# A change to a kernel

A Trainium2 kernel in raw Bass. Each change is traced through the code before it is run; then its result is given, and at the end why.

## The inputs

From the reference program:

~~~python
kernel_name = 'mk_metaformer_d4_conv_nhwc384_r4_c60a18'
~~~

The reference program's inputs, by name, type and shape:

~~~text
x: float32 [16, 16, 16, 96]
L0_conv_Wqkv: float32 [96, 288]
L0_conv_bqkv: float32 [288]
L0_conv_Wm: float32 [96, 96]
L0_conv_bm: float32 [96]
L0_conv_rel_table: float32 [49, 3]
L0_ffn_W1: float32 [384, 96]
L0_ffn_b1: float32 [384]
L0_ffn_W2: float32 [96, 384]
L0_ffn_b2: float32 [96]
L1_conv_w_qkv: float32 [96, 288]
L1_conv_w_out: float32 [96, 96]
L1_conv_b_out: float32 [96]
L1_ffn_gate_w: float32 [96, 4]
L1_ffn_gate_b: float32 [4]
L1_ffn_w1: float32 [4, 96, 384]
L1_ffn_b1: float32 [4, 384]
L1_ffn_w2: float32 [4, 384, 96]
L1_ffn_b2: float32 [4, 96]
L2_conv_w_pw1: float32 [96, 192]
L2_conv_star_scale: float32 [1]
L2_conv_star_bias: float32 [1]
L2_conv_w1: float32 [2, 8, 24, 24]
L2_conv_b1: float32 [2, 8, 24]
L2_conv_w2: float32 [2, 8, 24, 24]
L2_conv_b2: float32 [2, 8, 24]
L2_conv_w_pw2: float32 [192, 96]
L2_ffn_gate_w: float32 [96, 4]
L2_ffn_gate_b: float32 [4]
L2_ffn_w1: float32 [4, 96, 384]
L2_ffn_b1: float32 [4, 384]
L2_ffn_w2: float32 [4, 384, 96]
L2_ffn_b2: float32 [4, 96]
L3_conv_pwconv1_w: float32 [96, 192]
L3_conv_act1_scale: float32 [1]
L3_conv_act1_bias: float32 [1]
L3_conv_fc1_w: float32 [96, 24]
L3_conv_mlp_scale: float32 [1]
L3_conv_mlp_bias: float32 [1]
L3_conv_fc2_w: float32 [24, 768]
L3_conv_complex_weights: float32 [14, 8, 4, 2]
L3_conv_pwconv2_w: float32 [192, 96]
L3_ffn_gate_w: float32 [96, 4]
L3_ffn_gate_b: float32 [4]
L3_ffn_w1: float32 [4, 96, 384]
L3_ffn_b1: float32 [4, 384]
L3_ffn_w2: float32 [4, 384, 96]
L3_ffn_b2: float32 [4, 96]
~~~

## The kernel

This version passes the check below. Parts that the changes do not touch are left out, as marked.

~~~python
import numpy as np
import concourse.bass as bass
from concourse import mybir
from contextlib import ExitStack
F32 = mybir.dt.float32
F32R = mybir.dt.float32r
ALU = mybir.AluOpType
ACT = mybir.ActivationFunctionType
AX = mybir.AxisListType
P = 128
IMGS, HW, C = 16, 16, 96
TOK = IMGS * HW * HW
TILES = TOK // P
GT = 4
GROUPS = TILES // GT
# ... lines 16 to 18 left out
HID, EXP = 384, 4
# ... lines 20 to 22 left out
WF = HW // 2 + 1
FR = HW * WF
HF = HW * HW // 4
NF = 4
# ... lines 27 to 36 left out
def program(nc, a, out):
    ctx = ExitStack()
    with ctx:
        def sb(name, shape, dt=F32):
            return ctx.enter_context(nc.sbuf_tensor(name, shape, dt))
        def sem(name):
            return ctx.enter_context(nc.semaphore(name))
        PS = ctx.enter_context(nc.psum_tensor("PS", [P, 8, 512], F32))
# ... lines 45 to 50 stand in the diff
        stats = sb("stats", [P, FT, 6])
        msum = sb("msum", [P, FT])
        mdif = sb("mdif", [P, FT])
# ... lines 54 to 77 left out
        PT = sb("PT", [P, HEADS, GTOK])
# ... lines 79 to 116 left out
        H = [sb(f"H{i}", [P, CK, GTOK]) for i in range(2)]
# ... lines 118 to 128 left out
        FDFT = sb("FDFT", [P, 2, 2 * FR])
# ... lines 130 to 136 left out
        SBc = [sb(f"SBc{i}", [P, 2]) for i in range(2)]
# ... lines 138 to 140 left out
        hflat = [H[i][:, :, :].rearrange("p a b -> p (a b)") for i in range(2)]
        WID = (2 * P, MED)
        R, HH = ([hflat[0][:, o:o + GT * w].rearrange("p (t m) -> p t m", t=GT) for w in WID] for o in (0, 1024))
        XP = [hflat[0][:, o:o + 1152].rearrange("p (q i f) -> p q i f", q=4, i=2) for o in (2048, 3200)]
        O1 = hflat[0][:, 4352:4352 + 1152].rearrange("p (q n) -> p q n", q=4)
        Z = hflat[1][:, 4608:4608 + 1152].rearrange("p (q n) -> p q n", q=4)
        CL = hflat[1][:, 0:1152].rearrange("p (q n) -> p q n", q=4)
# ... lines 148 to 154 stand in the diff
        PA = [hflat[1][:, o:o + HEADS * GTOK].rearrange("p (h t) -> p h t", h=HEADS) for o in (3072, 4608)]
        kT = hflat[0][:, 4608:4608 + HEADS * GTOK].rearrange("p (h t) -> p h t", h=HEADS)
        Y1 = [hflat[1][:, o:o + CH * FT * P].rearrange("p (c n) -> p c n", c=CH) for o in (0, CH * FT * P)]
        FX = hflat[0][:, CH * FT * P:CH * FT * P + FT * C].rearrange("p (t c) -> p t c", t=FT)
        FT_BANKS = (slice(0, 2), slice(5, 7))
        YH = hflat[0][:, 0:CH * FT * P].rearrange("p (c n) -> p c n", c=CH)
        EH = hflat[0][0:49, 0:16 * P].rearrange("p (j n) -> p j n", j=16)
        cwx = sb("cwx", [112, 2 * NF])
        RB = sb("RB", [112, 3, 2 * HF])
        CW = Y2[0:NF].rearrange("p t c -> p (t c)")[:, 0:8 * HF]
        CWS = sb("CWS", [P, 8 * HF], F32R)
# ... lines 166 to 177 left out
        RTm = sb("RTm", [C, 2, 2, NF])
        RT = [sb(f"RT{i}", [P, 4, C], F32R) for i in range(2)]
# ... lines 180 to 187 left out
        xu = [sem(f"x_updated{i}") for i in range(8)]
# ... lines 189 to 201 left out
        h_pe, r_a, sq_a, h_v, dft_pe, xf_a, m1_pe, o1_a, m2_pe, z_a = (
            sem(n) for n in ("h_pe", "r_a", "sq_a", "h_v", "dft_pe", "xf_a", "m1_pe", "o1_a", "m2_pe", "z_a"))
        c_v, zx_p, o_v, pp_pe, ps_a, id_pe = (sem(n) for n in ("c_v", "zx_p", "o_v", "pp_pe", "ps_a", "id_pe"))
        cw_pe, cw_a, w_pe, prod_v, y_p, pool_v, f1_pe, rt_a, rt_v, f2_pe, rt_pe, rt_x, le_a = (
            sem(n) for n in ("cw_pe", "cw_a", "w_pe", "prod_v", "y_p", "pool_v", "f1_pe", "rt_a", "rt_v", "f2_pe",
                             "rt_pe", "rt_x", "le_a"))
        cw_v, rt_h, sq_v = sem("cw_v"), sem("rt_h"), sem("sq_v")
        stored, rt_m, gb_p, pad_v = (sem(n) for n in ("stored", "rt_m", "gb_p", "pad_v"))
        block = ctx.enter_context(nc.Block())
        EW, MW = (4, 14, 18), 8
        UB = (0, 1, 2, 3, 6, 0, 1, 2, 3, 6, 0, 1)
# ... lines 213 to 219 stand in the diff
        def xg(g):
            return X[:, ds(g * (GT * C), GT * C)]
        def walk(eng, body, first, lo, hi, last):
# ... lines 223 to 229 left out
        def has(g, n, least=0, most=GROUPS - 1):
            return not isinstance(g, int) or least <= g + n <= most
        def after(eng, s, value):
            if not (isinstance(value, int) and value <= 0):
                eng.wait_ge(s, value)
# ... lines 235 to 244 left out
        PREPS = {0: 7, 2: 9, 3: 9, 4: 9, 5: 9, 6: 9, 7: 7}
# ... lines 246 to 345 left out
        def _(pool):
# ... lines 347 to 350 left out
            def normalise(m, eps, n, have, part, x, xn, turned, done):
# ... lines 352 to 357 left out
                pool.tensor_tensor(m2[:, 0:n], stats[:, 0:n, 2], stats[:, 0:n, 5], ALU.add).then_inc(part, 1)
# ... lines 359 to 361 left out
                pool.tensor_scalar(m2[:, 0:n], m2[:, 0:n], 1.0 / C, eps, ALU.mult, ALU.add).then_inc(part, 1)
                pool.wait_ge(part, 6 * m + 2)
                pool.tensor_tensor(ve[:, 0:n], mdif[:, 0:n], quarter[:, 0:n], ALU.mult).then_inc(part, 1)
                after(pool, turned, m)
                pool.tensor_tensor(xn, x, rows(mean), ALU.subtract).then_inc(part, 1)
                pool.wait_ge(part, 6 * m + 3)
                pool.tensor_tensor(ve[:, 0:n], ve[:, 0:n], m2[:, 0:n], ALU.add).then_inc(part, 1)
# ... lines 369 to 371 left out
                pool.tensor_tensor(xn, xn, rows(rs), ALU.mult).then_inc(done, 1)
            def prep(phase, k, n):
# ... lines 374 to 380 left out
            def moe(phase, k, e):
                def body(g, p):
                    b, n = 8 * e + g, 3 * (8 * e + g)
                    if has(g, 3, 2, PREPS[phase]):
                        prep(phase, k, g + 3)
                    if has(g, 0):
                        pool.wait_ge(gate_v, NGV * b + NGV)
                        after(pool, xu[phase], g)
                        pool.tensor_tensor(GB, G[:].unsqueeze(3).to_broadcast([P, GT, EXP, C]),
                                           B2[e][:].unsqueeze(1).to_broadcast([P, GT, EXP, C]), ALU.mult).then_inc(gb_p, 1)
                        pool.wait_ge(gb_p, n + 1)
                        pool.tensor_tensor(GB[:, :, 0:2, :], GB[:, :, 0:2, :], GB[:, :, 2:4, :], ALU.add).then_inc(gb_p, 1)
                        pool.wait_ge(gb_p, n + 2)
                        pool.tensor_tensor(GB[:, :, 0, :], GB[:, :, 0, :], GB[:, :, 1, :], ALU.add).then_inc(gb_p, 1)
                    if has(g, 1):
                        pool.wait_ge(gate_v, NGV * (b + 1) + 4)
                        pool.tensor_tensor(ex[:, :, :].rearrange("p t e -> p (t e)"), euler[:],
                                           dl[:, :, :].rearrange("p t e -> p (t e)"), ALU.pow).then_inc(gexp_p, 1)
                    if has(g, 0):
                        pool.wait_ge(gb_p, n + 3)
                        pool.wait_ge(comb_v, 4 * b + 4)
                        x = xg(g).rearrange("p (t c) -> p t c", t=GT)
                        pool.tensor_tensor(x, x, GB[:, :, 0, :], ALU.add).then_inc(xu[phase], 1)
                moe_walk(pool, body)
            def mixer2(g, p):
                if has(g, 3, 2, PREPS[4]):
                    prep(4, 3, g + 3)
                if has(g, 0):
                    for j in range(4):
                        pool.wait_ge(z_a, 4 * g + j + 1)
                        after(pool, o_v, 4 * g)
# ... lines 412 to 428 stand in the diff
                ins = pool.memset(PA[i], 0.0)
            ins.then_inc(ms_p, 1)
            for i in range(2):
# ... lines 432 to 439 left out
            prep(2, 1, 0)
# ... lines 441 to 449 left out
        def _(act):
            with nc.allow_non_contiguous_dma(reason="small weights"):
                act.dma_start(ident[:], a["k_ident"]).then_inc(watt, 16)
# ... lines 453 to 464 left out
            def prep_hi(m, p, ups=None):
                act.wait_ge(tp_pe, m + 1)
                if ups is None:
                    after(act, xt_used, m - 1)
                else:
                    act.wait_ge(up_pe, ups)
                act.activation(XH[p][0:C, :], TB, ACT.Copy).then_inc(hi_a, 1)
# ... lines 472 to 475 left out
            def attention(phase, ka):
                bs = 32 if ka == 0 else 64
                def body(g, p):
# ... lines 479 to 481 left out
                    if has(g, 0) and ka == 1:
                        after(act, pv_pe, n)
                        for h in range(2):
                            act.wait_ge(ptp_pe, 3 * g + h + 1)
                            act.activation(PT[:, h, :], bank(h), ACT.Copy).then_inc(pt_a, 1)
# ... lines 487 to 493 left out
                    if has(g, 2):
                        act.wait_ge(q_pe, n + 3)
                        after(act, s_pe, n + 2)
                        act.activation(qT[0:C, :], bank(0, 512, C), ACT.Copy, scale=QSCALE).then_inc(q_a, 1)
# ... lines 498 to 505 left out
                    if has(g, 1):
                        act.wait_ge(xt_used, m + 2)
                        act.activation(V[:].rearrange("p t c -> p (t c)"), bank(2, GT * C), ACT.Copy).then_inc(v_a, 1)
# ... lines 509 to 514 left out
            for q in range(-1, FG):
                if 0 <= q + 1 < FG:
                    for j in range(6):
# ... lines 518 to 520 left out
                        act.activation(Y1[(q + 1) % 2][:, c, u * 3 * P:(u + 1) * 3 * P], bank(j % 3, 3 * P), ACT.Identity,
                                       bias=b1c[:, c:c + 1]).then_inc(y1_a, 1)
                if q + 2 < FG:
                    ffn_hi(q + 2)
                if 0 <= q + 1 < FG:
                    for c in range(CH):
                        act.wait_ge(cl_v, 3 * (q + 1) + c + 1)
                        after(act, fd_pe, 2 * (q + 1))
                        act.activation(YH[:, c, :], Y1[(q + 1) % 2][:, c, :], ACT.Gelu, scale=qs[:, 0:1]).then_inc(ge_a, 1)
# ... lines 530 to 532 left out
            def moe(phase, k, e):
                def gelus(b, p, lo, hi):
                    for c in range(lo, hi):
                        act.wait_ge(up_pe, CK * b + c + 1)
                        after(act, dn_pe, 4 * b - 4)
                        act.activation(H[p][:, c, :], bank(UB[c]), ACT.Gelu, bias=B1[e][:, c:c + 1]).then_inc(gelu_a, 1)
                def body(g, p):
                    if has(g, 1):
                        gelus(8 * e + g + 1, 1 - p, 0, 3)
                    if has(g, 2, 2, PREPS[phase]):
                        prep_hi(8 * k + g + 2, p, CK * (8 * e + g + 1))
                    if has(g, 1):
                        gelus(8 * e + g + 1, 1 - p, 3, CK)
                moe_walk(act, body)
            def mix_relu(kc, k, g):
                s = 8 * kc + g + 1
                if kc == 0:
                    after(act, h_v, 2 * s)
                act.wait_ge(h_pe, s + 1)
                for i in range(2):
                    if i == 1:
                        act.wait_ge(xt_used, 8 * k + g + 2)
# ... lines 555 to 595 stand in the diff
                if has(g, 0):
                    for j in range(4):
                        act.wait_ge(m1_pe, 4 * g + j + 1)
                        after(act, m2_pe, 4 * g)
                        act.activation(O1[:, j, :], bank(B1B[j], 2 * FR), ACT.Relu, bias=BB[0][:, j:j + 1]).then_inc(o1_a, 1)
# ... lines 601 to 614 stand in the diff
            def routing_relu(i):
                act.wait_ge(f1_pe, i + 1)
                act.activation(hr[:], TB[0:24, 0:2], ACT.Relu, scale=1.0 / (HW * HW)).then_inc(rt_a, 1)
                act.wait_ge(rt_a, 2 * i + 1)
                act.activation(hq[:], hr[:], ACT.Square).then_inc(rt_a, 1)
            def routing_exp(i):
                act.wait_ge(rt_v, 5 * i + 3)
                act.activation(le[:], lg[:], ACT.Exp).then_inc(le_a, 1)
            def routing_hi(i, p):
                act.wait_ge(rt_pe, i + 1)
# ... lines 625 to 635 stand in the diff
                routing_exp(i)
                routing_hi(i, i)
            def mixer3(g, p):
                if has(g, 1, 2):
# ... lines 640 to 657 stand in the diff
        def _(dve):
            for i in range(3):
                dve.memset(GBr[i][:, EXP:], 0.0)
            dve.memset(raw[C:P, :], 0.0).then_inc(ms_v, 1)
            def halves(hi, lo, src, count):
                dve.tensor_copy(hi, src).then_inc(split_v, 1)
                dve.wait_ge(split_v, count + 1)
                dve.tensor_tensor(lo, src, hi.bitcast(F32), ALU.subtract).then_inc(split_v, 1)
            def prep_stats(m, n, prev, this):
                if isinstance(n, int) and n >= GROUPS:
                    dve.wait_ge(this, n - GROUPS + 1)
                    n = n - GROUPS
                elif isinstance(prev, tuple):
                    dve.wait_ge(*prev)
                else:
                    dve.wait_ge(prev, n + 1)
                after(dve, xn_p, m)
                for t in range(GT):
                    ins = dve.bn_stats(stats[:, t, :], xt(n, t))
                ins.then_inc(st_v, 1)
            def prep_lo(m, p, pool=None):
                dve.wait_ge(hi_a, m + 1)
                dve.tensor_tensor(XL[p][0:C, :], TB, XH[p][0:C, :].bitcast(F32), ALU.subtract).then_inc(lo_v, 1)
                if pool is not None:
                    after(dve, f1_pe, pool - 1)
                    dve.tensor_reduce(pl[:, p, :], TB.rearrange("p (i n) -> p i n", i=2), AX.X, ALU.add).then_inc(pool_v, 1)
# ... lines 684 to 699 left out
            def attention(phase, ka, prev):
# ... lines 701 to 706 left out
                def body(g, p):
                    n, m = 8 * ka + g, 8 * ka + g
                    prep = has(g, 3, 2, PREPS[phase])
                    if prep:
                        prep_stats(m + 3, g + 3, prev, upd)
                    if has(g, 1) and ka == 0:
                        dve.wait_ge(s_pe, n + 2)
                        after(dve, tr_v, g + 1)
                        dve.tensor_tensor(sct, scores(0).rearrange("p u t h j -> p (u t) h j"),
                                          BI[:].unsqueeze(1).to_broadcast([P, GT, HEADS, bs]), ALU.add).then_inc(sc_r, 1)
# ... lines 717 to 844 left out
            def zero_rows(e, buffers):
                dve.wait_ge(dn_pe, 4 * GROUPS * (e + 1))
                for b in buffers:
                    ins = dve.memset(b[C:P], 0.0)
                ins.then_inc(pad_v, 1)
# ... lines 850 to 923 left out
            def gating_head(b, m, b_layer):
                dve.wait_ge(xt_used, m + 1)
                dve.tensor_tensor(gs[:], GP.rearrange("p (t e) -> p t e", t=GT),
                                  GBr[b_layer][:].unsqueeze(1).to_broadcast([P, GT, 2 * EXP]), ALU.add).then_inc(gate_v, 1)
                dve.wait_ge(gate_v, NGV * b + 1)
                sc = gs[:, :, 0:EXP]
                dve.tensor_tensor(sc, sc, gs[:, :, EXP:], ALU.add).then_inc(gate_v, 1)
# ... lines 931 to 933 left out
                dve.tensor_tensor(dl[:], sc, smx[:].unsqueeze(2).to_broadcast([P, GT, EXP]), ALU.subtract).then_inc(gate_v, 1)
            def gating_tail(b):
# ... lines 936 to 940 left out
                dve.tensor_reduce(s0[:], ex[:], AX.X, ALU.add).then_inc(gate_v, 1)
# ... lines 942 to 946 left out
                dve.tensor_tensor(cg[:], cg[:], ce[:], ALU.add).then_inc(gate_v, 1)
                dve.wait_ge(gate_v, NGV * b + 7)
                dve.tensor_reduce(rk[:], cg[:], AX.X, ALU.add).then_inc(gate_v, 1)
                dve.wait_ge(gate_v, NGV * b + 8)
                dve.scalar_tensor_tensor(me[:], rk[:], 2.0, ex[:], ALU.is_lt, ALU.mult).then_inc(gate_v, 1)
                dve.wait_ge(gate_v, NGV * b + 9)
                dve.tensor_reduce(s1[:], me[:], AX.X, ALU.add).then_inc(gate_v, 1)
                dve.wait_ge(gate_v, NGV * b + 10)
                dve.scalar_tensor_tensor(s1[:], s0[:], 1e-9, s1[:], ALU.mult, ALU.add).then_inc(gate_v, 1)
# ... lines 956 to 958 left out
                dve.tensor_tensor(G[:], me[:], s0[:].unsqueeze(2).to_broadcast([P, GT, EXP]), ALU.mult).then_inc(gate_v, 1)
# ... lines 960 to 970 left out
            def moe(phase, k, e, pool_next=False):
                def body(g, p):
                    b, m = 8 * e + g, 8 * k + g
                    if has(g, 3, 2, PREPS[phase]):
                        prep_stats(m + 3, g + 3, xu[phase - 1], xu[phase])
                    if has(g, 2, 2, PREPS[phase]):
                        prep_lo(m + 2, p, g + 2 - GROUPS if pool_next and isinstance(g, int) and g + 2 >= GROUPS else None)
                    if has(g, 0):
                        for t in range(2):
                            combine(b, g, t)
                    if has(g, 1):
                        gating_head(b + 1, m + 1, e)
                    if has(g, 0):
                        for t in range(2, GT):
                            combine(b, g, t)
                    if has(g, 1):
# ... lines 987 to 1008 stand in the diff
            def mixer2(g, p):
                m = 24 + g
                prep = has(g, 2, 2, PREPS[4])
# ... lines 1012 to 1018 stand in the diff
                    after(dve, pp_pe, 2 * g)
                    for j in range(4):
                        c, h = j // 2, j % 2
                        if j == 2 and has(g, -1):
                            mix_x(0, g - 1, xu[4])
                        dve.wait_ge(z_a, 4 * g + j + 1)
                        dve.tensor_scalar(CL[:, j, :], Z[:, j, :], LAMBDA, -LAMBDA, ALU.min, ALU.max).then_inc(c_v, 1)
                        dve.wait_ge(c_v, 4 * g + j + 1)
                        dve.wait_ge(zx_p, 4 * g + j + 1)
                        for r in range(2):
                            ins = dve.tensor_tensor(OU[64 * h:64 * h + 64, c, :, r * FR:(r + 1) * FR],
                                                    ZX[64 * r:64 * r + 64, j, :].rearrange("p (i f) -> p i f", i=2),
                                                    CL[64 * r:64 * r + 64, j, :].rearrange("p (i f) -> p i f", i=2), ALU.subtract)
                        ins.then_inc(o_v, 1)
                if has(g, -1) and not has(g, 0):
                    mix_x(0, g - 1, xu[4])
                if isinstance(g, int) and g == 5:
                    expert_weights(2)
# ... lines 1037 to 1045 stand in the diff
                dve.wait_ge(rt_v, 5 * i + 2)
                dve.tensor_tensor(lg[:], L, lmx[:].unsqueeze(1).to_broadcast([C, NF, 2, 2]), ALU.subtract).then_inc(rt_v, 1)
            def routing_norm(i):
                dve.wait_ge(le_a, i + 1)
                dve.tensor_reduce(lsum[:], le[:].rearrange("p f c i -> p c i f"), AX.X, ALU.add).then_inc(rt_v, 1)
                dve.wait_ge(rt_v, 5 * i + 4)
                dve.reciprocal(lrc[:], lsum[:]).then_inc(rt_v, 1)
                dve.wait_ge(rt_v, 5 * i + 5)
                after(dve, rt_pe, i)
                dve.tensor_tensor(RTm[:].rearrange("p c i f -> p f c i"), le[:],
# ... lines 1056 to 1062 stand in the diff
                ins = dve.tensor_copy(CWS[row:row + NF, :], CW[:])
            ins.then_inc(cw_v, 1)
# ... lines 1065 to 1071 stand in the diff
                m = 40 + g
                prep = has(g, 2, 2, PREPS[6])
                def products(order):
# ... lines 1075 to 1105 stand in the diff
        def _(pe):
            def three(o, wh, wl, xh, xl):
                pe.matmul(o, wh, xh, start=True, stop=False)
                pe.matmul(o, wh, xl, start=False, stop=False)
                return pe.matmul(o, wl, xh, start=False, stop=True)
            def prep_turn(m, windows=False, extra=None):
                pe.wait_ge(xn_p, m + 1)
                after(pe, lo_v, m)
                if extra:
                    after(pe, *extra)
                for t in range(GT):
                    o = TB[:, t * P:(t + 1) * P]
                    if windows:
                        o = o.rearrange("p (h r c) -> p r h c", h=2, r=8)
                    ins = pe.transpose(o, XN[:, t, :], ident[:])
                ins.then_inc(tp_pe, 1)
            def weight_sums():
                pe.wait_ge(wt_v, 3)
                pe.matmul(PS[:, 3, 0:FG], onesf[0:C, :], gsum[0:C, 0:FG], start=True, stop=True)
                pe.matmul(PS[:, 4, 0:FG], onesf[:], gsum2[:, 0:FG], start=True, stop=True).then_inc(wt_pe, 1)
# ... lines 1126 to 1132 left out
            def ffn_up(q, j):
# ... lines 1134 to 1139 left out
                pe.matmul(bank(j % 3, 3 * P), w, FL[:, us], start=False, stop=True).then_inc(fu_pe, 1)
            def attention(phase, ka):
                wh, wl = WAh[ka], WAl[ka]
                bs = 32 if ka == 0 else 64
                def body(g, p):
                    n, m = 8 * ka + g, 8 * ka + g
                    more = has(g, 1)
                    if ka == 0 and isinstance(g, int) and g == GROUPS - 1:
                        pe.wait_ge(q_a, GROUPS)
                        pe.wait_ge(k_a, GROUPS)
# ... lines 1150 to 1152 left out
                    if more:
                        pe.wait_ge(q_a, n + 2)
                        pe.wait_ge(k_a, n + 2)
                        for t in range(GT):
                            for w in range(P // bs):
                                rows, ts = slice(w * bs, (w + 1) * bs), slice(t * P + w * bs, t * P + (w + 1) * bs)
# ... lines 1159 to 1168 left out
                    if has(g, 0):
# ... lines 1170 to 1174 left out
                        weights = PT if ka == 1 else PA[p]
# ... lines 1176 to 1191 left out
                    if more:
                        xh, xl = XH[1 - p], XL[1 - p]
                        for t in range(GT):
                            ts = slice(t * P, (t + 1) * P)
# ... lines 1196 to 1272 left out
            def moe(phase, k, e, busy):
# ... lines 1274 to 1287 left out
                def gate(b, p):
                    after(pe, gate_v, NGV * b - NGV + 1)
                    for t in range(GT):
                        ts, o = slice(t * P, (t + 1) * P), 2 * t * EXP
# ... lines 1292 to 1294 left out
                def down(b, g, p, t):
                    Y = bank(4 + t % 2, EXP * C)
                    if t == 0:
                        if isinstance(g, int) and g == 0:
                            pe.wait_ge(xu[phase - 1], GROUPS)
# ... lines 1300 to 1337 left out
            def mix_h(kc, k, g, p):
                m = 8 * k + g
                pe.wait_ge(lo_v, m + 2)
                for t in range(GT):
                    ts = slice(t * P, (t + 1) * P)
                    ins = three(PS[:, HB[kc][t // 2], (t % 2) * WID[kc]:(t % 2 + 1) * WID[kc]], XH[1 - p][0:C, ts], XL[1 - p][0:C, ts],
                                PWh[kc][:], PWl[kc][:])
                    if t == 1:
                        ins.then_inc(h_pe, 1)
                ins.then_inc(xt_used, 1)
            def mix_dft(kc, g, images=BY_IMAGE):
                s = 8 * kc + g + 1
# ... lines 1350 to 1361 stand in the diff
                        ins.then_inc(dft_pe, 1)
# ... lines 1363 to 1372 stand in the diff
                    if kc == 1:
                        pe.wait_ge(y_p, 4 * g + 2 * i + 2)
# ... lines 1375 to 1383 stand in the diff
                s = 8 * kc + g
                pe.wait_ge(ps_a, 2 * s + 2)
                for kk in range(2):
                    o = bank(IB[kc], GT * C).rearrange("p (i k c) -> p k i c", i=2, k=2)[:, kk]
                    for n in range(3 - kc):
                        if kc == 0:
                            w, x = GDFT[:, n, kk * P:(kk + 1) * P], PSs[:, :, n * C:(n + 1) * C]
                        else:
                            w, x = GD3[:, n * (1 + kk), :], PF3[:, :, n * C:(n + 1) * C]
                        ins = pe.matmul(o, w, x, start=n == 0, stop=n == 2 - kc)
                ins.then_inc(id_pe, 1)
            def block_mlp(w, src, banks, done, g=0):
                for j in range(4):
                    if banks[j] == IB[0] and w == 0:
                        after(pe, o_v, 4 * g - 1)
                    pe.matmul(bank(banks[j], 2 * FR), BW[w][:, j, :], src[:, j], start=True, stop=True).then_inc(done, 1)
            def mixer2(g, p):
# ... lines 1401 to 1405 left out
                if has(g, 0):
                    pe.wait_ge(xf_a, 4 * g + 4)
                    block_mlp(0, XP[p].rearrange("p q i f -> p q (i f)"), B1B, m1_pe, g)
                if has(g, -1):
                    if has(g, 1):
                        pe.wait_ge(r_a, 2 * (g + 1) + 1)
                    pe.wait_ge(o_v, 4 * g)
                    mix_channels(0, g - 1)
                if has(g, 0):
                    if has(g, 1):
                        pe.wait_ge(r_a, 2 * (g + 1) + 2)
# ... lines 1417 to 1419 left out
                if has(g, -1):
                    if not has(g, 0):
                        pe.wait_ge(xu[4], GROUPS - 1)
                    mix_tokens(0, g - 1)
                if has(g, 1):
                    mix_dft(0, g)
            pe.wait_ge(xu[3], GROUPS)
            pe.wait_ge(split_v, 14)
            mixer_walk(pe, mixer2, GROUPS)
            pe.wait_ge(split_v, 18)
            moe(5, 4, 1, IB[0])
# ... lines 1431 to 1437 stand in the diff
            def route_logits(i):
                pe.wait_ge(rt_v, 5 * i + 1)
                for f in range(NF):
                    for c in range(2):
                        n = 16 + (f * 2 + c) * 2
                        w = f * MED + c * C
                        ins = pe.matmul(TB[:, n:n + 2], fc2[:, w:w + C], hh[:], start=True, stop=True)
                ins.then_inc(f2_pe, 1)
# ... lines 1446 to 1452 stand in the diff
                route_in(i, i)
                route_logits(i)
# ... lines 1455 to 1496 stand in the diff
    col = np.arange(32)
    same = ((i[:, None] % 32) // 16 == col[None, :] // 16).astype(np.float64)
    k["k_bm0"], k["k_bm1"] = same, (same - 1) * BIG
# ... lines 1500 to 1570 left out
~~~

## The check

Each version is built for the chip and then run in the instruction-level simulator with its race detector on. The run must end, and the outputs must be finite and agree with the reference within bounds. A version can fail by a data race, a semaphore race, a deadlock, NaN or inf, wrong values, a read of memory that it has not written, or a refusal by the build. The simulator fills memory that was never written with NaN and refuses most reads of bytes that still belong to an earlier tile.

## Change 1, to the kernel above

~~~diff
--- before.py
+++ after.py
@@ -45,6 +45,7 @@
         def bank(i, n=512, rows=P):
             return PS[0:rows, i, 0:n]
         TB = bank(7, 512, C)
+        RTB = bank(3, 4 * C, NF)
         GP = PS[:, 4, EXP * C:EXP * C + GT * 2 * EXP]
         X = sb("X", [P, TILES * C])
         ident = sb("ident", [P, P])
@@ -148,7 +149,7 @@
         ZX = hflat[1][:, 1152:2304].rearrange("p (q n) -> p q n", q=4)
         XF = [hflat[0][0:C, o:o + 1024].rearrange("p (c r i f) -> p c r i f", c=2, r=2, i=2) for o in (2048, 3200)]
         HA = hflat[0][:, 4352:4352 + GT * MED].rearrange("p (t m) -> p t m", t=GT)
-        OF = hflat[1][:, 2304:2304 + 1024].rearrange("p (c i n) -> p c i n", c=2, i=2)
+        OF = [hflat[1][:, o:o + 1024].rearrange("p (c i n) -> p c i n", c=2, i=2) for o in (2304, 3840)]
         PF3 = hflat[1][:, 3456:3456 + 384].rearrange("p (i n) -> p i n", i=2)
         OU = hflat[1][:, 2304:2304 + 1152].rearrange("p (c i n) -> p c i n", c=2, i=2)
         PSs = hflat[1][:, 3456:3456 + 576].rearrange("p (i n) -> p i n", i=2)
@@ -213,7 +214,8 @@
         NGV = 13
         NWFFT = 6 + 2 + 4 + 5 + 2 * (8 + 4) + 5
         BY_IMAGE = (0, 2, 1, 3)
-        DB, PB, IB = ((0, 4, 6, 5), (6, 0, 4, 2)), ((5, 1), (6, 4)), (3, 5)
+        DB, PB, IB = (0, 4, 6, 5), (5, 1), (3, 2)
+        WB, SB3, PB3, CWB = (0, 1, 0, 1), (6, 4), 5, (0, 1, 2, 6)
         HB, B1B, B2B = ((1, 2), (4, 5)), (3, 0, 6, 4), (0, 6, 2, 1)
         def xt(g, t):
             return X[:, ds(g * (GT * C) + t * C, C)]
@@ -412,17 +414,22 @@
                         pool.tensor_tensor(ZX[:, j, :], Z[:, j, :], XP[p][:, j, :, :].rearrange("p i f -> p (i f)"), ALU.add)\
                             .then_inc(zx_p, 1)
             def mixer3(g, p):
-                if has(g, 0):
-                    for n, j in enumerate(BY_IMAGE):
+                def sums(order):
+                    for n in order:
+                        j = BY_IMAGE[n]
                         pool.wait_ge(prod_v, 2 * (4 * g + n) + 2)
-                        pool.wait_ge(pp_pe, 16 + 2 * g)
-                        o = OF[0:C, j // 2, j % 2, :].rearrange("p (e r n) -> p e r n", e=2, r=2)
+                        pool.wait_ge(pp_pe, 14 + 2 * g)
+                        o = OF[p][0:C, j // 2, j % 2, :].rearrange("p (e r n) -> p e r n", e=2, r=2)
                         for r in range(2):
                             ins = pool.tensor_tensor(o[:, :, r, :], MA[:, j, r, :].rearrange("p (e n) -> p e n", e=2),
                                                      MB[:, j, 1 - r, :].rearrange("p (e n) -> p e n", e=2), ALU.add)
                         ins.then_inc(y_p, 1)
+                if has(g, 0):
+                    sums((0, 1))
                 if has(g, 3, 2, PREPS[6]):
                     prep(6, 5, g + 3)
+                if has(g, 0):
+                    sums((2, 3))
             prep(0, 0, 0)
             prep(0, 0, 1)
             for i in range(2):
@@ -555,41 +562,38 @@
                     ts = slice(2 * i, 2 * i + 2)
                     act.activation(R[kc][:, ts, :], bank(HB[kc][i], 2 * WID[kc]).rearrange("p (t m) -> p t m", t=2), ACT.Relu)\
                        .then_inc(r_a, 1)
-                    if kc == 1:
-                        act.wait_ge(r_a, 2 * s + i + 1)
-                        act.activation(R[kc][:, ts, :], R[kc][:, ts, :], ACT.Square).then_inc(sq_a, 1)
-                        act.wait_ge(sq_a, 4 * g + 4 + 2 * i + 1)
-                        after(act, h_v, 2 * s)
-                        act.activation(HH[kc][:, ts, :], R[kc][:, ts, :], ACT.Identity, bias=SBc[kc][:, 1:2],
-                                       scale=SBc[kc][:, 0:1]).then_inc(sq_a, 1)
-            def mix_spectrum(kc, g, p, order=(0, 1, 2, 3)):
-                s = 8 * kc + g + 1
-                for n in order:
-                    j = BY_IMAGE[n]
+            def mix_star(g, i):
+                ts = slice(2 * i, 2 * i + 2)
+                act.wait_ge(r_a, 2 * (8 + g + 1) + i + 1)
+                act.activation(R[1][:, ts, :], R[1][:, ts, :], ACT.Square).then_inc(sq_a, 1)
+                act.wait_ge(sq_a, 4 * g + 4 + 2 * i + 1)
+                after(act, h_v, 2 * (8 + g + 1))
+                act.activation(HH[1][:, ts, :], R[1][:, ts, :], ACT.Identity, bias=SBc[1][:, 1:2], scale=SBc[1][:, 0:1])\
+                   .then_inc(sq_a, 1)
+            def mix_spectrum(g, p):
+                for n, j in enumerate(BY_IMAGE):
                     c, i = j // 2, j % 2
-                    act.wait_ge(dft_pe, 4 * s + n + 1)
-                    if kc == 0:
-                        after(act, zx_p, 4 * g)
-                    else:
-                        after(act, prod_v, 8 * g)
-                    if kc == 0:
-                        for h in range(2):
-                            for r in range(2):
-                                ins = act.activation(XP[1 - p][64 * r:64 * r + 64, 2 * c + h, i, :],
-                                                     PS[64 * h:64 * h + 64, DB[kc][j], r * FR:(r + 1) * FR], ACT.Copy)
-                        ins.then_inc(xf_a, 1)
-                    else:
-                        act.activation(XF[1 - p][:, c, :, i, :],
-                                       bank(DB[kc][j], 4 * HF, C).rearrange("p (r f) -> p r f", r=2), ACT.Copy).then_inc(xf_a, 1)
-            def mix_out(kc, g):
-                s = 8 * kc + g
+                    act.wait_ge(dft_pe, 4 * g + 4 + n + 1)
+                    after(act, zx_p, 4 * g)
+                    for h in range(2):
+                        for r in range(2):
+                            ins = act.activation(XP[1 - p][64 * r:64 * r + 64, 2 * c + h, i, :],
+                                                 PS[64 * h:64 * h + 64, DB[j], r * FR:(r + 1) * FR], ACT.Copy)
+                    ins.then_inc(xf_a, 1)
+            def mix_image(g, p, i):
+                act.wait_ge(dft_pe, 4 * (8 + g + 1) + 2 * i + 2)
+                after(act, prod_v, 8 * g)
+                act.activation(XF[1 - p][:, :, :, i, :], bank(SB3[i], 512, C).rearrange("p (c r f) -> p c r f", c=2, r=2), ACT.Copy)\
+                   .then_inc(xf_a, 2)
+            def mix_out(g):
                 for i in range(2):
-                    act.wait_ge(pp_pe, 2 * s + i + 1)
-                    after(act, id_pe, s)
-                    if kc == 0:
-                        act.activation(PSs[0:C, i, :], bank(PB[kc][i], 3 * C, C), ACT.Copy).then_inc(ps_a, 1)
-                    else:
-                        act.activation(PF3[:, i, :], bank(PB[kc][i], 2 * C), ACT.Copy).then_inc(ps_a, 1)
+                    act.wait_ge(pp_pe, 2 * g + i + 1)
+                    after(act, id_pe, g)
+                    act.activation(PSs[0:C, i, :], bank(PB[i], 3 * C, C), ACT.Copy).then_inc(ps_a, 1)
+            def mix_images_out(g):
+                act.wait_ge(pp_pe, 16 + 2 * g + 2)
+                act.wait_ge(id_pe, 8 + g)
+                act.activation(PF3, PS[:, PB3, 0:4 * C].rearrange("p (i n) -> p i n", i=2), ACT.Copy).then_inc(ps_a, 2)
             def mixer2(g, p):
                 if has(g, 1):
                     mix_relu(0, 3, g)
@@ -601,14 +605,14 @@
                 if has(g, 2, 2, PREPS[4]):
                     prep_hi(24 + g + 2, p)
                 if has(g, -1):
-                    mix_out(0, g - 1)
+                    mix_out(g - 1)
                 if has(g, 0):
                     for j in range(4):
                         act.wait_ge(m2_pe, 4 * g + j + 1)
                         after(act, o_v, 4 * g)
                         act.activation(Z[:, j, :], bank(B2B[j], 2 * FR), ACT.Identity, bias=BB[1][:, j:j + 1]).then_inc(z_a, 1)
                 if has(g, 1):
-                    mix_spectrum(0, g, p)
+                    mix_spectrum(g, p)
             moe(3, 2, 0)
             mixer_walk(act, mixer2, GROUPS)
             moe(5, 4, 1)
@@ -625,11 +629,11 @@
                 after(act, w_pe, 4 * (i - 1))
                 for row in (0, 64):
                     ins = act.activation(RT[p][row:row + NF, :, :].rearrange("p q c -> p (q c)"),
-                                         TB[0:NF, 128:128 + 4 * C], ACT.Copy)
+                                         RTB, ACT.Copy)
                 ins.then_inc(rt_h, 1)
             for j in range(4):
                 act.wait_ge(cw_pe, j + 1)
-                act.activation(CW[:, 2 * j * HF:2 * (j + 1) * HF], bank(j, 2 * HF, NF), ACT.Copy,
+                act.activation(CW[:, 2 * j * HF:2 * (j + 1) * HF], bank(CWB[j], 2 * HF, NF), ACT.Copy,
                                scale=-1.0 if j == 3 else 1.0).then_inc(cw_a, 1)
             for i in range(2):
                 routing_relu(i)
@@ -640,18 +644,21 @@
                     routing_exp(g + 1)
                 if has(g, 1):
                     mix_relu(1, 5, g)
+                    mix_star(g, 0)
+                if has(g, 2, 2, PREPS[6]):
+                    prep_hi(40 + g + 2, p)
+                if has(g, -1):
+                    mix_images_out(g - 1)
+                if has(g, 1):
+                    mix_star(g, 1)
                 if has(g, 1, 2):
                     routing_hi(g + 1, 1 - p)
-                if has(g, -1):
-                    mix_out(1, g - 1)
-                if has(g, 2, 2, PREPS[6]):
-                    prep_hi(40 + g + 2, p)
                 if has(g, 1):
-                    mix_spectrum(1, g, p, (0, 1))
+                    mix_image(g, p, 0)
                 if has(g, 2, 2):
                     routing_relu(g + 2)
                 if has(g, 1):
-                    mix_spectrum(1, g, p, (2, 3))
+                    mix_image(g, p, 1)
             mixer_walk(act, mixer3, GROUPS)
             moe(7, 6, 2)
         @block.vector
@@ -987,22 +994,22 @@
                         gating_tail(b + 1)
                 moe_walk(dve, body)
             moe(3, 2, 0)
-            def mix_h(kc, g):
-                s = 8 * kc + g + 1
-                after(dve, dft_pe, 4 * s)
+            def mix_h(g):
+                after(dve, dft_pe, 4 * g + 4)
                 for i in range(2):
                     ts = slice(2 * i, 2 * i + 2)
-                    if kc == 1:
-                        dve.wait_ge(sq_a, 4 * g + 4 + 2 * i + 2)
-                        dve.tensor_tensor(HA[:, 2 * i, :], HH[1][:, 2 * i, :], HH[1][:, 2 * i + 1, :], ALU.add)
-                        dve.tensor_tensor(HA[:, 2 * i + 1, :], HH[1][:, 2 * i, :], HH[1][:, 2 * i + 1, :], ALU.subtract)\
-                           .then_inc(h_v, 1)
-                    if kc == 0:
-                        dve.wait_ge(r_a, 2 * s + i + 1)
-                        dve.tensor_tensor(R[kc][:, ts, :], R[kc][:, ts, :], R[kc][:, ts, :], ALU.mult).then_inc(sq_v, 1)
-                        dve.wait_ge(sq_v, 2 * s + i + 1)
-                        dve.tensor_scalar(HH[0][:, ts, :], R[0][:, ts, :], SBc[0][:, 0:1], SBc[0][:, 1:2], ALU.mult, ALU.add)\
-                           .then_inc(h_v, 1)
+                    dve.wait_ge(r_a, 2 * g + 2 + i + 1)
+                    dve.tensor_tensor(R[0][:, ts, :], R[0][:, ts, :], R[0][:, ts, :], ALU.mult).then_inc(sq_v, 1)
+                    dve.wait_ge(sq_v, 2 * g + 2 + i + 1)
+                    dve.tensor_scalar(HH[0][:, ts, :], R[0][:, ts, :], SBc[0][:, 0:1], SBc[0][:, 1:2], ALU.mult, ALU.add)\
+                       .then_inc(h_v, 1)
+            def mix_halves(g, i):
+                s = 8 + g + 1
+                dve.wait_ge(dft_pe, 4 * s)
+                dve.wait_ge(sq_a, 4 * g + 4 + 2 * i + 2)
+                upper, lower = HH[1][:, 2 * i, :], HH[1][:, 2 * i + 1, :]
+                dve.tensor_tensor(HA[:, 2 * i, :], upper, lower, ALU.add)
+                dve.tensor_tensor(HA[:, 2 * i + 1, :], upper, lower, ALU.subtract).then_inc(h_v, 1)
             def mix_x(kc, g, upd):
                 dve.wait_ge(id_pe, 8 * kc + g + 1)
                 dve.tensor_tensor(xg(g), xg(g), bank(IB[kc], GT * C), ALU.add).then_inc(upd, 1)
@@ -1012,7 +1019,7 @@
                 if has(g, 3, 2, PREPS[4]):
                     prep_stats(m + 3, g + 3, xu[3], xu[4])
                 if has(g, 1):
-                    mix_h(0, g)
+                    mix_h(g)
                 if prep:
                     prep_lo(m + 2, p)
                 if has(g, 0):
@@ -1037,9 +1044,10 @@
             zero_rows(0, [PSs])
             mixer_walk(dve, mixer2, GROUPS)
             moe(5, 4, 1, pool_next=True)
-            def routing(i):
+            def routing_star(i):
                 dve.wait_ge(rt_a, 2 * i + 2)
                 dve.tensor_scalar(hh[:], hq[:], msb[:, 0:1], msb[:, 1:2], ALU.mult, ALU.add).then_inc(rt_v, 1)
+            def routing_max(i):
                 dve.wait_ge(f2_pe, i + 1)
                 L = TB[:, 16:16 + 4 * NF].rearrange("p (f c i) -> p f c i", f=NF, c=2)
                 dve.tensor_reduce(lmx[:], L.rearrange("p f c i -> p c i f"), AX.X, ALU.max).then_inc(rt_v, 1)
@@ -1056,7 +1064,7 @@
                                   lrc[:].unsqueeze(1).to_broadcast([C, NF, 2, 2]), ALU.mult).then_inc(rt_m, 1)
             def routing_out(i, p):
                 dve.wait_ge(rt_h, i + 1)
-                dve.tensor_tensor(RT[p][32:32 + NF, :, :].rearrange("p q c -> p (q c)"), TB[0:NF, 128:128 + 4 * C],
+                dve.tensor_tensor(RT[p][32:32 + NF, :, :].rearrange("p q c -> p (q c)"), RTB,
                                   RT[p][0:NF, :, :].rearrange("p q c -> p (q c)").bitcast(F32), ALU.subtract).then_inc(rt_x, 1)
             dve.wait_ge(cw_a, 4)
             for row in (0, 32):
@@ -1065,7 +1073,8 @@
             dve.wait_ge(cw_v, 1)
             dve.tensor_tensor(CWS[64:64 + NF, :], CW[:], CWS[0:NF, :].bitcast(F32), ALU.subtract).then_inc(cw_v, 1)
             for i in range(2):
-                routing(i)
+                routing_star(i)
+                routing_max(i)
                 routing_norm(i)
                 routing_out(i, i)
             def mixer3(g, p):
@@ -1075,31 +1084,35 @@
                     for n in order:
                         j = BY_IMAGE[n]
                         c, i = j // 2, j % 2
-                        W = bank(j, 8 * HF, C).rearrange("p (k r f) -> p k r f", k=2, r=2)
+                        W = bank(WB[n], 8 * HF, C).rearrange("p (k r f) -> p k r f", k=2, r=2)
                         dve.wait_ge(w_pe, 4 * g + n + 1)
                         dve.wait_ge(xf_a, 32 + 4 * g + n + 1)
                         after(dve, y_p, 4 * g)
                         dve.tensor_tensor(MA[:, j, :, :], XF[p][:, c, :, i, :], W[:, 0], ALU.mult).then_inc(prod_v, 1)
                         dve.tensor_tensor(MB[:, j, :, :], XF[p][:, c, :, i, :], W[:, 1], ALU.mult).then_inc(prod_v, 1)
                 if has(g, 1, 2):
+                    routing_max(g + 1)
+                if has(g, 3, 2, PREPS[6]):
+                    prep_stats(m + 3, g + 3, xu[5], xu[6])
+                if has(g, 1, 2):
                     routing_norm(g + 1)
-                if has(g, 1):
-                    mix_h(1, g)
                 if has(g, 0):
                     products((0, 1))
+                if has(g, 1):
+                    mix_halves(g, 0)
+                if prep:
+                    prep_lo(m + 2, p, g + 2 if has(g, 2, 2) else None)
+                if has(g, 0):
+                    products((2, 3))
+                if has(g, 1):
+                    mix_halves(g, 1)
+                if has(g, -1):
+                    mix_x(1, g - 1, xu[6])
                 if has(g, 1, 2):
                     routing_out(g + 1, 1 - p)
-                if has(g, 0):
-                    products((2, 3))
-                if has(g, -1):
-                    mix_x(1, g - 1, xu[6])
-                if prep:
-                    prep_lo(m + 2, p, g + 2 if has(g, 2, 2) else None)
-                if has(g, 3, 2, PREPS[6]):
-                    prep_stats(m + 3, g + 3, xu[5], xu[6])
                 if has(g, 2, 2):
-                    routing(g + 2)
-            zero_rows(1, [OF])
+                    routing_star(g + 2)
+            zero_rows(1, OF)
             mixer_walk(dve, mixer3, GROUPS)
             moe(7, 6, 2)
         @block.tensor
@@ -1350,12 +1363,10 @@
                 for j in images:
                     c, i = j // 2, j % 2
                     pe.wait_ge(h_v, 2 * s + i + 1)
-                    if kc == 0 and DB[0][j] in B2B[0:2]:
-                        after(pe, z_a, 4 * g + 1 + B2B.index(DB[0][j]))
-                    if kc == 1 and j in BY_IMAGE[2:]:
-                        after(pe, prod_v, 8 * g + 2 * BY_IMAGE.index(j) - 2)
+                    if kc == 0 and DB[j] in B2B[0:2]:
+                        after(pe, z_a, 4 * g + 1 + B2B.index(DB[j]))
                     if kc == 1:
-                        spectrum = bank(DB[1][j], 4 * HF, C).rearrange("p (r e n) -> p e r n", r=2, e=2)
+                        spectrum = PS[0:C, SB3[i], 4 * c * HF:4 * (c + 1) * HF].rearrange("p (r e n) -> p e r n", r=2, e=2)
                         for half_ky in range(2):
                             ins = pe.matmul(spectrum[:, half_ky], HA[:, 2 * i + half_ky, c * C:(c + 1) * C], FD3[:, half_ky, :],
                                             start=True, stop=True)
@@ -1363,10 +1374,10 @@
                         continue
                     for kk in range(2):
                         w = WID[kc] // 2
-                        ins = pe.matmul(bank(DB[kc][j], 2 * FR, w), HH[kc][:, 2 * i + kk, c * w:(c + 1) * w], FDFT[:, kk, :],
+                        ins = pe.matmul(bank(DB[j], 2 * FR, w), HH[kc][:, 2 * i + kk, c * w:(c + 1) * w], FDFT[:, kk, :],
                                         start=kk == 0, stop=kk == 1)
                     ins.then_inc(dft_pe, 1)
-            def mix_channels(kc, g):
+            def mix_channels(kc, g, p=0):
                 if isinstance(g, int) and g == 0:
                     pe.wait_ge(pad_v, kc + 1)
                 for i in range(2):
@@ -1375,9 +1386,9 @@
                     for n in range(3 - kc):
                         for c in range(2):
                             if kc == 0:
-                                o, w = PS[0:C, PB[0][i], n * C:(n + 1) * C], OU[:, c, i, n * C:(n + 1) * C]
+                                o, w = PS[0:C, PB[i], n * C:(n + 1) * C], OU[:, c, i, n * C:(n + 1) * C]
                             else:
-                                o, w = PS[:, PB[1][i], n * C:(n + 1) * C], OF[:, c, i, n * P:(n + 1) * P]
+                                o, w = PS[:, PB3, (2 * i + n) * C:(2 * i + n + 1) * C], OF[p][:, c, i, n * P:(n + 1) * P]
                             ins = pe.matmul(o, w, PO[kc][:, c, :], start=c == 0, stop=c == 1)
                     ins.then_inc(pp_pe, 1)
             def mix_tokens(kc, g):
@@ -1431,7 +1442,7 @@
             pe.wait_ge(xu[5], GROUPS)
             cwv = cwx[:].rearrange("p (f r) -> p f r", r=2)
             for j in range(4):
-                pe.matmul(bank(j, 2 * HF, NF), cwv[:, :, j // 2], RB[:, (0, 1, 2, 2)[j], :], start=True, stop=True).then_inc(cw_pe, 1)
+                pe.matmul(bank(CWB[j], 2 * HF, NF), cwv[:, :, j // 2], RB[:, (0, 1, 2, 2)[j], :], start=True, stop=True).then_inc(cw_pe, 1)
             def route_in(i, p):
                 pe.wait_ge(pool_v, i + 1)
                 pe.matmul(TB[0:24, 0:2], fc1[:], pl[:, p, :], start=True, stop=True).then_inc(f1_pe, 1)
@@ -1446,7 +1457,7 @@
             def route_turn(i):
                 pe.wait_ge(rt_m, i + 1)
                 for q in range(4):
-                    ins = pe.transpose(TB[0:NF, 128 + q * C:128 + (q + 1) * C], RTm[:, q // 2, q % 2, :], ident[0:C, 0:C])
+                    ins = pe.transpose(RTB[:, q * C:(q + 1) * C], RTm[:, q // 2, q % 2, :], ident[0:C, 0:C])
                 ins.then_inc(rt_pe, 1)
             for i in range(2):
                 after(pe, rt_x, i)
@@ -1455,42 +1466,42 @@
                 route_turn(i)
             pe.wait_ge(cw_v, 2)
             def mixer3(g, p):
+                def weights(order):
+                    for n in order:
+                        pe.matmul(bank(WB[n], 8 * HF, C), RT[p][:, BY_IMAGE[n], :], CWS[:], start=True, stop=True).then_inc(w_pe, 1)
                 if has(g, 1):
                     if has(g, 0):
-                        pe.wait_ge(xf_a, 32 + 4 * g + 2)
-                    if isinstance(g, int):
-                        after(pe, xu[6], g - 1)
+                        pe.wait_ge(xf_a, 32 + 4 * g + 4)
                     mix_h(1, 5, g, p)
                 if has(g, 0):
                     pe.wait_ge(rt_x, g + 1)
                     pe.wait_ge(xf_a, 32 + 4 * g + 4)
                     after(pe, prod_v, 8 * g)
-                    for j in BY_IMAGE:
-                        pe.matmul(bank(j, 8 * HF, C), RT[p][:, j, :], CWS[:], start=True, stop=True).then_inc(w_pe, 1)
+                    weights((0, 1))
+                if has(g, 2, 2, PREPS[6]):
+                    prep_turn(40 + g + 2, False, (rt_v, 5 * (g + 1 if has(g, 1) else GROUPS - 1) + 3))
                 if has(g, 1, 2):
                     route_turn(g + 1)
                 if has(g, -1):
                     if has(g, 1):
-                        pe.wait_ge(r_a, 2 * (8 + g + 1) + 1)
-                    mix_channels(1, g - 1)
-                    if has(g, 1):
                         pe.wait_ge(r_a, 2 * (8 + g + 1) + 2)
-                    else:
+                    mix_channels(1, g - 1, 1 - p)
+                if has(g, 0):
+                    pe.wait_ge(prod_v, 8 * g + 4)
+                    weights((2, 3))
+                if has(g, -1):
+                    if not has(g, 0):
                         pe.wait_ge(xu[6], g - 1)
                     mix_tokens(1, g - 1)
-                if has(g, 2, 2, PREPS[6]):
-                    prep_turn(40 + g + 2, False, (rt_x, g + 2 if has(g, 2, 2, 8) else GROUPS))
-                if has(g, 1):
-                    mix_dft(1, g, BY_IMAGE[:2])
                 if has(g, 2, 2):
                     route_in(g + 2, p)
                 if has(g, 1):
-                    mix_dft(1, g, BY_IMAGE[2:])
+                    mix_dft(1, g)
                 if has(g, 2, 2):
                     route_logits(g + 2)
             mixer_walk(pe, mixer3, GROUPS)
             pe.wait_ge(split_v, 22)
-            moe(7, 6, 2, -1)
+            moe(7, 6, 2, IB[1])
 def shape_constants():
     k = {"k_ident": np.eye(P)}
     i = np.arange(P)
~~~

### Trace

1. Hunks in order.
- `RTB = bank(3, 4 * C, NF)`: routing transposes go to bank 3.
- `OF` becomes two views of hflat[1], at 2304 and 3840.
- Banks: `IB` = (3, 2), `WB` = (0, 1, 0, 1), `SB3` = (6, 4), `PB3` = 5, `CWB` = (0, 1, 2, 6). `HB[1]` stays (4, 5).
- Pool mixer3: `sums((0, 1))`, prep, `sums((2, 3))`; the `pp_pe` wait becomes 14 + 2g.
- Act: `mix_star`, `mix_image` (xf_a += 2) and `mix_images_out` (ps_a += 2) are split out; mixer3 is reordered.
- DVE: `mix_halves`, `routing_star` and `routing_max` are split out; `zero_rows(1, OF)`; mixer3 is reordered.
- PE: spectrum in `SB3`, channels in `PB3`, weights in two pairs, earlier prep_turn with an `rt_v` wait, one dft call, and `moe(7, 6, 2, IB[1])`.

2. SBUF ranges. hflat[1] has 12 * 512 = 6144 columns. OF[0] is 2304..3328, PF3 is 3456..3840 and OF[1] is 3840..4864, all disjoint. PSs (3456..4032) and Z (4608..5760) overlap OF[1] but belong to mixer2. Pad rows 96..127 of both views are zeroed after `dn_pe` reaches 64, so moe(5) has finished reading H. PE is ordered after them through DVE's `prod_v` and Pool's `y_p`. MA and MB are defined in lines left out, so their distance from OF[1] cannot be checked.

3. Does Pool overwrite OF too early? Group g writes OF[p], last read by group g-2. PE's `pp_pe` after group g-2 is 16 + 2(g-1) = 14 + 2g, which is the new wait. At g=0 the wait for 14 is weak, but `prod_v` 2 comes from DVE after zero_rows, so H[1] is already free. At g=8 PE reads `OF[1 - p]`; the walker is left out, but XF's existing p / 1-p alternation gives OF[1], which Pool wrote at g=7. Closed.

4. Spectrum layout. PE writes c at columns 256c of bank 6 (i=0), then of bank 4 (i=1); n = 0, 1 are j = 0, 2, both image 0. Act reads (c r f) = 2*2*128 = 512 after `dft_pe` 4(8+g+1)+2i+2. This matches four increments per group, with 32 from mixer2. The single start/stop matmuls leave other columns' data intact: the Trainium skill's PSUM page says the start flag clears bits, not data. Act reads bank 6 while PE writes bank 4, so there is no collision.

5. Counts with steps of 2. `xf_a` starts at 32 and goes to 34, 36 for group 0. DVE waits 33, 34 for image 0 and 35, 36 for image 1, so each is met only by the right copy. PE waits 32+4g+4. XF[1-p] is rewritten after `prod_v` 8g, which covers group g-1. `ps_a` goes from 16 to 18 and mix_tokens waits 2*8+2 = 18. The overview of the skill says compute semaphores increment by 1, without naming a refusal of 2. Every printed compute increment before was 1, so a build check here is a remaining risk.

6. Banks 4 and 5. mix_h(g+1) writes bank 4 after `xf_a` 32+4g+4, so Act has finished its spectrum. Bank 5's last reader is mix_images_out(g-2), and PE waited its `ps_a` in mix_tokens one iteration before. mix_channels(g-1) then overwrites bank 5 after `r_a` 2(8+g+1)+2, both relus having read. Act reads PF3 only after both images (`pp_pe` 16+2g+2), so it cannot meet the second image's write. At g=8 no h exists and the earlier `ps_a` wait suffices. dft into bank 4 waits `h_v`, which follows the relu through `sq_a`.

7. Banks 0 and 1. Pair (0, 1) waits `prod_v` 8g. Pair (2, 3) waits `prod_v` 8g+4, which is both products of n=0 and n=1. At g=3 the values are 24 and 28. MA/MB reuse waits `y_p` 4g. Closed.

8. Bank 2, where `after(pe, xu[6], g - 1)` was removed. Could mix_tokens(g-1) overwrite what mix_x(g-2) reads? In iteration g PE has waited `prod_v` 8g+4. DVE issued mix_x(g-2) in iteration g-1, before those products, and the skill gives DVE a strict FIFO whose next operation starts only once the pipe has emptied. At g=8 the explicit `pe.wait_ge(xu[6], g - 1)` waits 7, set by mix_x(6) in iteration 7. Entry to moe(7) passes busy bank 2 in the form already used with bank 3; its body is left out.

9. Bank 3. route_turn(g+1) follows `rt_x` g+1 in the same iteration, so Act and DVE have both read group g's RTB. The prelude has `after(pe, rt_x, i)`. moe(5)'s use ended at `xu[5]` 8. CW's bank 6 is read before `cw_v` 2. Rows 0..3 start at partition 0 and the operand shapes match.

10. Bank 7. Does the earlier prep_turn destroy logits still being read? It waits `rt_v` 5(g+1)+3; the subtract producing +3 is the last reader of L for g+1. At g=0 this is 8, satisfied by the prelude; at g=6 and g=7 it is 38. Then hi, lo and pooling read TB, and route_in(g+2) waits `pool_v` g+3. route_logits waits `rt_v` 5(g+2)+1, after the relu. The order is closed.

11. Cycle search, iteration g=3.
- PE: mix_h(4), weights of 3, prep_turn(45) needing `rt_v` 23, route_turn(4) needing `rt_m` 5, channels(2), weights (2, 3), tokens(2), route_in(5), dft(4), logits(5).
- DVE gives `rt_v` 23 first, then stats, norm after Act's leading exp(4), then products (0, 1), which release PE's second weights.
- mix_halves(3, 0) needs star 0; prep_lo needs prep_hi(45), which Act issues after star 0.
- Act's mix_images_out(2) needs channels(2), which needs `y_p` 12 from Pool's previous iteration. Star 1 then frees mix_halves 1, and mix_x(2) follows tokens(2).
- Pool's prep of g+3 needs `tp_pe` 46 from prep_turn(45), which needs only Pool's previous prep.
- routing_relu(5) precedes mix_image 1, but route_in precedes dft on PE.
No cycle appears. At g=5, prep_stats with n=8 waits `xu[6]` 1, from iteration 1, so moving it before mix_x is harmless.

12. Same-engine hazards. Square waits `r_a`, Identity waits `sq_a`, and HH[1] reuse waits `h_v`. HA reuse waits `dft_pe` 4(8+g+1). hh is rewritten by star(g+2) after `f2_pe` g+2. PF3 reuse waits `id_pe` 8+g. All are covered.

13. Weighing. No fault is established. The riskiest new access is mix_tokens writing bank 2 with no direct `xu[6]` wait; `pe.wait_ge(prod_v, 8 * g + 4)` closes it. Remaining doubts are the increments of 2, the unseen MA/MB placement and moe's handling of bank 2. The forecast is a pass.

Verdict before the run: it passes the check (chance of passing: 79 in 100).

### Result

The version passed the check. It also gave the right result on a Trainium2 chip.

## Why change 1 passed

A near version failed with a data race:

~~~text
PsumBankConflict: PSUM bank conflict (core 0): Activation READ(PS) and the earlier PE WRITE(PS) both use PSUM bank 6, partitions 0-31, and nothing orders them: the earlier instruction is PE instruction #3878 and engine Activation is only synchronized with PE instructions through #3876.
Prior Instruction I-12110 :  PE Matmult out=[dt.float32@PS_set+3392:[[4096, 96], [128, 2], [1, 64]]] in=[dt.float32@sg2_set+128:[[288, 128], [1, 128]], dt.float32@H0_set+4640:[[6144, 128], [1, 96]]] start_tensor_calc=True stop_tensor_calc=True tile_size=(128, 128) tile_position=(0, 0)  update:S[dft_pe]++1
[cut]
~~~

From that version to this one (the hunks that bear on the fault; 3 others are left out):

~~~diff
--- before.py
+++ after.py
@@ -571,32 +571,28 @@
                 act.activation(HH[1][:, ts, :], R[1][:, ts, :], ACT.Identity, bias=SBc[1][:, 1:2], scale=SBc[1][:, 0:1])\
                    .then_inc(sq_a, 1)
-            def mix_spectrum(kc, g, p, order=(0, 1, 2, 3)):
-                s = 8 * kc + g + 1
-                for n in order:
-                    j = BY_IMAGE[n]
+            def mix_spectrum(g, p):
+                for n, j in enumerate(BY_IMAGE):
                     c, i = j // 2, j % 2
-                    act.wait_ge(dft_pe, 4 * s + n + 1)
-                    if kc == 0:
-                        after(act, zx_p, 4 * g)
-                    else:
-                        after(act, prod_v, 8 * g)
-                    if kc == 0:
-                        for h in range(2):
-                            for r in range(2):
-                                ins = act.activation(XP[1 - p][64 * r:64 * r + 64, 2 * c + h, i, :],
-                                                     PS[64 * h:64 * h + 64, DB[j], r * FR:(r + 1) * FR], ACT.Copy)
-                        ins.then_inc(xf_a, 1)
-                    else:
-                        act.activation(XF[1 - p][:, c, :, i, :],
-                                       PS[0:C, SB3[i], 4 * c * HF:4 * (c + 1) * HF].rearrange("p (r f) -> p r f", r=2), ACT.Copy).then_inc(xf_a, 1)
-            def mix_out(kc, g):
-                s = 8 * kc + g
+                    act.wait_ge(dft_pe, 4 * g + 4 + n + 1)
+                    after(act, zx_p, 4 * g)
+                    for h in range(2):
+                        for r in range(2):
+                            ins = act.activation(XP[1 - p][64 * r:64 * r + 64, 2 * c + h, i, :],
+                                                 PS[64 * h:64 * h + 64, DB[j], r * FR:(r + 1) * FR], ACT.Copy)
+                    ins.then_inc(xf_a, 1)
+            def mix_image(g, p, i):
+                act.wait_ge(dft_pe, 4 * (8 + g + 1) + 2 * i + 2)
+                after(act, prod_v, 8 * g)
+                act.activation(XF[1 - p][:, :, :, i, :], bank(SB3[i], 512, C).rearrange("p (c r f) -> p c r f", c=2, r=2), ACT.Copy)\
+                   .then_inc(xf_a, 2)
+            def mix_out(g):
                 for i in range(2):
-                    act.wait_ge(pp_pe, 2 * s + i + 1)
-                    after(act, id_pe, s)
-                    if kc == 0:
-                        act.activation(PSs[0:C, i, :], bank(PB[i], 3 * C, C), ACT.Copy).then_inc(ps_a, 1)
-                    else:
-                        act.activation(PF3[:, i, :], PS[:, PB3, 2 * i * C:2 * (i + 1) * C], ACT.Copy).then_inc(ps_a, 1)
+                    act.wait_ge(pp_pe, 2 * g + i + 1)
+                    after(act, id_pe, g)
+                    act.activation(PSs[0:C, i, :], bank(PB[i], 3 * C, C), ACT.Copy).then_inc(ps_a, 1)
+            def mix_images_out(g):
+                act.wait_ge(pp_pe, 16 + 2 * g + 2)
+                act.wait_ge(id_pe, 8 + g)
+                act.activation(PF3, PS[:, PB3, 0:4 * C].rearrange("p (i n) -> p i n", i=2), ACT.Copy).then_inc(ps_a, 2)
             def mixer2(g, p):
                 if has(g, 1):
@@ -659,9 +655,9 @@
                     routing_hi(g + 1, 1 - p)
                 if has(g, 1):
-                    mix_spectrum(1, g, p, (0,))
+                    mix_image(g, p, 0)
                 if has(g, 2, 2):
                     routing_relu(g + 2)
                 if has(g, 1):
-                    mix_spectrum(1, g, p, (1, 2, 3))
+                    mix_image(g, p, 1)
             mixer_walk(act, mixer3, GROUPS)
             moe(7, 6, 2)
~~~

The tightest place is the spectrum: both halves of one image now share a bank. `SB3` = (6, 4), and PE writes c=0 and then c=1 to the same bank. `act.wait_ge(dft_pe, 4 * (8 + g + 1) + 2 * i + 2)` keeps Act out until both have completed, and one copy then takes all 512 columns.

The near version read each half after `4 * s + n + 1`. For n=0 that left PE free to write n=1 into bank 6 during the copy. The message fits exactly: `PS_set+3392` is 6·512 + 256 + 64, so c=1, `half_ky` 1, from `H0_set+4640` = 4352 + 192 + 96. Act was synchronized only through #3876, and #3878 is that half's last matmul. The Act instruction is likely the n=0 copy, since the cut message does not print it.

The deciding rule is in the message and on the skill's PSUM page: two engines on one bank and quadrant need an order, even at disjoint columns.

`mix_images_out` applies the same rule to bank 5. It waits `16 + 2 * g + 2`, where the near version waited per image. No printed message shows that pair.

The trace in hindsight. The forecast was right. Step 4 decided it, with the `dft_pe` count and the bank 6 / bank 4 split; the last step ranked bank 2 higher.
Step 6: "Act reads PF3 only after both images" is false: Act writes PF3 and reads bank 5.
Step 8: "starts only once the pipe has emptied" is false as a general rule: the skill's VectorE page says an operation that is not held starts earlier. The order through `prod_v` 8g+4 rests on the in-order queue.
Step 11: "which needs only Pool's previous prep" is false: prep_turn(45) also waits `lo_v` 45 and `rt_v` 23, behind weights (0, 1) on PE.
The pass settles the increments of 2. Placement of MA/MB, the walker and moe's bank 2 handling rested on left-out lines; no fault showed there.

To carry over. When tiles that were copied one by one are packed into one PSUM bank, check that the reader waits for the last write to that bank, not just for its own columns, or that the producer's next write to that bank waits for the reader, and that the count matches the producer's order.
